# A change to a kernel

A Trainium2 kernel in raw Bass. Each change is traced through the code before it is run; then its result is given, and at the end why.

## The kernel

This version passes the check below. Lines that stand in the diff are not repeated here, as marked.

~~~python
# ... lines 1 to 3 stand in the diff
ALU = mybir.AluOpType
ACT = mybir.ActivationFunctionType
AX = mybir.AxisListType
F32 = mybir.dt.float32
F32R = mybir.dt.float32r
EPS = 1e-5
def regions(T):
    third = T // 3
    rest = T - 2 * third
    return (0, 0, third), (2 * third, third, rest), (third, third + rest, third)
def moe_lowrank_kernel(nc, xT_d, w_d, cols_d, rows_d, base_d, W2_d, b2_d, out_d):
    D, B, T = xT_d.shape
    NE = w_d.shape[0]
    E = NE - 1
    SHARED = E
    NC = w_d.shape[2] // (2 * D)
    H = NC * 128
    R, QD = b2_d.shape
    Q = QD // D
    REGIONS = regions(T)
    HEAD, PROP = REGIONS[0][2], REGIONS[1][2]
    SPAN = {0: (0, T), 1: (0, HEAD + PROP), 2: (HEAD, T), 3: (0, T), SHARED: (0, T)}
    HALVES = 2
# ... lines 27 to 32 stand in the diff
    STEP = 128 + HB
    def unit(i):
        u = i // NC
        return u // NE, ORDER[u % NE], i % NC, u
    with ExitStack() as ctx:
        def sb(name, shape, dt=F32):
            return ctx.enter_context(nc.sbuf_tensor(name, shape, dt))
        def pb(name):
            return ctx.enter_context(nc.psum_tensor(name, [128, 512], F32))
        def sem(name):
            return ctx.enter_context(nc.semaphore(name))
        xT = sb("xT", [128, B, T])
# ... lines 45 to 51 stand in the diff
        EB2 = EB1 + NE * NC
        BIAS1 = EB2 + NE
        GAMMA, BETA = BIAS1 + 1, BIAS1 + 2
        GW = BETA + 1
        TW = GW + 3 * E
        OWN = TW + 2 * E
        condT = cols[:, 0:B]
# ... lines 59 to 70 stand in the diff
        wide = sb("wide", [128, R * STEP], F32R)
        h = sb("h", [128, NH, 512])
        h_hi, h_lo = sb("h_hi", [128, NH, 512], F32R), sb("h_lo", [128, NH, 512], F32R)
        acc = sb("acc", [128, B, T])
        mid = sb("mid", [128, B, T])
        oT = sb("oT", [128, B, T])
        ones = sb("ones", [8, 128])
        sums = sb("sums", [128, 3, B])
        joint = sb("joint", [128, 3, B])
        pooled = sb("pooled", [128, 3, B])
        sil = sb("sil", [128, 4, B])
        mod_s = sb("mod_s", [8, 2 * E])
        lg = sb("lg", [8, 7, E])
        sc = sb("sc", [8, 6])
        cmp = sb("cmp", [8, E, 2, E])
        cmpm = sb("cmpm", [8, E, 2, E])
# ... lines 87 to 93 stand in the diff
        cT = sb("cT", [128, B])
        hc = sb("hc", [128, B])
        part = sb("part", [2 * HALF_ROWS, QD])
        lr = sb("lr", [2 * HALF_ROWS, Q, D])
# ... lines 98 to 103 stand in the diff
        x_in = [sem(f"x_in{i}") for i in range(HALVES)]
        w_in = [sem(f"w_in{k}") for k in range(2 * NE)]
        cols_in = sem("cols_in")
        rows_in = sem("rows_in")
        base_in = sem("base_in")
        W2_in = [sem(f"W2_in{c}") for c in range(2)]
        b2_in = sem("b2_in")
        out_done = sem("out_done")
        consts_ok = sem("consts_ok")
        rstd_ok = sem("rstd_ok")
        w_lo_pool = sem("w_lo_pool")
        W2_lo_ok = sem("W2_lo_ok")
        spread_ok = sem("spread_ok")
        cnT_ok = sem("cnT_ok")
        hpre_ok = sem("hpre_ok")
        logit_ok = sem("logit_ok")
        wbc_ok = sem("wbc_ok")
        adapt_ok = sem("adapt_ok")
        merge_ok = sem("merge_ok")
        z_ok = sem("z_ok")
        y_ok = sem("y_ok")
        mid_ok = sem("mid_ok")
# ... lines 126 to 132 stand in the diff
        hi_ok = sem("hi_ok")
        midg_ok = sem("midg_ok")
        ln_step = sem("ln_step")
        cn_ok = sem("cn_ok")
        cT_ok = sem("cT_ok")
        x1_hi = sem("x1_hi")
        x_lo_ok = sem("x_lo_ok")
        w_hi_ok = sem("w_hi_ok")
        w_lo_ok = sem("w_lo_ok")
        W2_hi_ok = sem("W2_hi_ok")
        pool_step = sem("pool_step")
# ... lines 144 to 149 stand in the diff
        xb_ok = sem("xb_ok")
        wide_ok = sem("wide_ok")
        part_ok = sem("part_ok")
        lr_ok = sem("lr_ok")
        merged = sem("merged")
        lo_ok = sem("lo_ok")
# ... lines 156 to 162 stand in the diff
            if k < DVE_LO:
                eng.wait_ge(w_lo_ok, k + 1)
            else:
                eng.wait_ge(w_lo_pool, k - DVE_LO + 1)
        def half(hf):
            return slice(hf * HB, (hf + 1) * HB)
        PIECES = ((0, HB), (HB, HB + HB // 2), (HB + HB // 2, B))
        MID_BANK = (S[0], S[1], Z[0])
        OUT_BANK = (S[2], Z[1], Z[2])
        block = ctx.enter_context(nc.Block())
        @block.sync
        def _(sp):
# ... lines 175 to 192 stand in the diff
            for n, (b0, b1) in enumerate(PIECES):
                sp.wait_ge(o_copied, n + 1)
                sp.dma_start(out_d[:, b0:b1, :], oT[:, b0:b1, :]).then_inc(out_done, 16)
# ... lines 196 to 211 stand in the diff
                                   ALU.subtract).then_inc(W2_lo_ok, 1)
            pool.wait_ge(lr_ok, 1)
            for k, q in ((0, 3), (1, 0)):
                pool.tensor_tensor(spread[:, k], lr[:, q, :].unsqueeze(1).broadcast_to([2 * HALF_ROWS, HB, D]),
                                   own.unsqueeze(2).broadcast_to([2 * HALF_ROWS, HB, D]),
# ... lines 217 to 233 stand in the diff
                n = HB * (hi - lo)
                act.wait_ge(z_ok, i + 1)
                if i >= NH:
                    act.wait_ge(lo_ok, i - NH + 1)
                b = EB1 + e * NC + c
                nc.scalar.activation(h[:, i % NH, 0:n], Z[i % NZ][:, 0:n], ACT.Gelu_apprx_tanh,
                                     bias=cols[:, b:b + 1]).then_inc(h_ok, 1)
            def hidden_hi(i):
                _, e, _, _ = unit(i)
                lo, hi = SPAN[e]
                n = HB * (hi - lo)
                act.wait_ge(h_ok, i + 1)
                if i >= NH:
                    act.wait_ge(y_ok, i - NH + 1)
                nc.scalar.activation(h_hi[:, i % NH, 0:n], h[:, i % NH, 0:n], ACT.Copy).then_inc(hi_ok, 1)
            for i in range(CHUNKS + 1):
                if i < CHUNKS:
                    gelu(i)
                if i >= 1:
                    hidden_hi(i - 1)
            for n, (b0, b1) in enumerate(PIECES):
                act.wait_ge(mid_ok, n + 1)
                nc.scalar.activation(mid[:, b0:b1, :].rearrange("p b t -> p (b t)"),
# ... lines 257 to 268 stand in the diff
                hf, e, c, _ = unit(i)
                lo, hi = SPAN[e]
                n = hi - lo
                if c == 0:
                    wait_split(pe, 2 * ORDER.index(e))
                    pe.wait_ge(x_lo_ok, hf + 1)
                if i >= NZ:
                    pe.wait_ge(h_ok, i - NZ + 1)
                o = Z[i % NZ][:, 0:HB * n].rearrange("p (b t) -> p b t", b=HB)
                xs = half(hf)
                ws = slice(c * 128, (c + 1) * 128)
                pe.matmul(o, w_hi[:, e, 0, ws], x_hi[:, xs, lo:hi], start=True, stop=False)
                pe.matmul(o, w_hi[:, e, 0, ws], x_lo[:, xs, lo:hi], start=False, stop=False)
                pe.matmul(o, w_lo[:, e, 0, ws], x_hi[:, xs, lo:hi], start=False, stop=True).then_inc(z_ok, 1)
            def y_product(i):
                _, e, c, u = unit(i)
                lo, hi = SPAN[e]
                n = HB * (hi - lo)
                if c == 0:
                    wait_split(pe, 2 * ORDER.index(e) + 1)
                    if u >= 2:
                        pe.wait_ge(acc_ok, u - 1)
                pe.wait_ge(lo_ok, i + 1)
                o = Y[u % 2][:, 0:n]
                s = i % NH
                ws = slice(c * 128, (c + 1) * 128)
                pe.matmul(o, w_hi[:, e, 1, ws], h_hi[:, s, 0:n], start=(c == 0), stop=False)
# ... lines 296 to 302 stand in the diff
                pe.wait_ge(pool_step, 7)
                for k in range(3):
                    pe.matmul(S[0][0:8, 0:E], pooled[:, k, :], gw[:, k, :], start=(k == 0), stop=False)
                pe.matmul(S[0][0:8, 0:E], ones[0:1, 0:8], gate_b, start=False, stop=True).then_inc(logit_ok, 1)
            def spread_weights():
                pe.wait_ge(wdiag_ok, 1)
                pe.matmul(S[1][:, 0:B * E], ones[:], wdiag[:].rearrange("p b e -> p (b e)"),
# ... lines 310 to 316 stand in the diff
                    pe.matmul(S[0][:], ws, W2_hi[:, r, :], start=(r == 0), stop=False)
                    mm = pe.matmul(S[0][:], ws, W2_lo[:, r, :], start=False, stop=(r == R - 1))
                if r1 == R:
                    mm.then_inc(adapt_ok, 1)
            def merge(m):
                hf, kind = m % 2, m // 2
                rr = slice(hf * HALF_ROWS, (hf + 1) * HALF_ROWS)
                pe.wait_ge(spread_ok, kind + 1)
                if m == 0:
                    pe.wait_ge(wbc_copied, 1)
                elif m == 1:
                    pe.wait_ge(hc_ok, 1)
                else:
                    pe.wait_ge(merged, m - 1)
                pe.matmul(S[1 + m % 2][:], lr[rr, 2 - kind, :], spread[rr, kind].rearrange("p b n -> p (b n)"),
                          start=True, stop=True).then_inc(merge_ok, 1)
            def mid_product(n):
                b0, b1 = PIECES[n]
                if n == 0:
                    pe.wait_ge(acc_ok, NE)
                    pe.wait_ge(lr_ok, 1)
                    pe.wait_ge(merged, 2)
                elif n == 1:
                    pe.wait_ge(acc_early, 1)
                    pe.wait_ge(merged, 3)
                else:
                    pe.wait_ge(acc_ok, HALVES * NE)
                for b in range(b0, b1):
                    j = b - b0
                    mm = pe.matmul(MID_BANK[n][:, j * T:(j + 1) * T], WM[:, b, :], acc[:, b, :], start=True, stop=True)
                mm.then_inc(mid_ok, 1)
            def out_product(n):
                b0, b1 = PIECES[n]
                pe.wait_ge(midg_ok, n + 1)
                pe.wait_ge(merged, 4)
                for b in range(b0, b1):
# ... lines 353 to 386 stand in the diff
                xs = half(hf)
                if hf == 0:
                    dve.wait_ge(x0_hi, 1)
                else:
                    dve.wait_ge(x_in[1], 16)
                    nc.vector.tensor_copy(x_hi[:, xs, :], xT[:, xs, :]).then_inc(x1_hi, 1)
                    dve.wait_ge(x1_hi, 1)
                nc.vector.tensor_tensor(x_lo[:, xs, :], xT[:, xs, :], x_hi[:, xs, :].bitcast(F32),
                                        ALU.subtract).then_inc(x_lo_ok, 1)
            def adaptive_hi(r):
                dve.wait_ge(W2_in[r // (R // 2)], 16)
                nc.vector.tensor_copy(W2_hi[:, r, :], W2[:, r, :]).then_inc(W2_hi_ok, 1)
            def layer_norm():
                dve.wait_ge(rows_in, 16)
                nc.vector.bn_stats(stats[:], cond).then_inc(ln_step, 1)
                dve.wait_ge(ln_step, 1)
                nc.vector.bn_aggr(mv[:, 0:2], stats[:]).then_inc(ln_step, 1)
                dve.wait_ge(ln_step, 2)
                nc.vector.tensor_scalar(mv[:, 2:3], mv[:, 1:2], EPS, None, ALU.add).then_inc(ln_step, 1)
            def normed():
                dve.wait_ge(rstd_ok, 1)
                nc.vector.tensor_scalar(cn[:], cond, mv[:, 0:1], mv[:, 3:4], ALU.subtract, ALU.mult).then_inc(cn_ok, 1)
            def affine_cond():
                dve.wait_ge(cols_in, 16)
                dve.wait_ge(cnT_ok, 1)
                nc.vector.tensor_scalar(cT[:], S[1][:, 0:B], cols[:, GAMMA:GAMMA + 1], cols[:, BETA:BETA + 1],
                                        ALU.mult, ALU.add).then_inc(cT_ok, 1)
            def silu():
                dve.wait_ge(exp_sil, 1)
                nc.vector.tensor_scalar(sil[:, 1, :], sil[:, 0, :], 1.0, None, ALU.add).then_inc(sil_step, 1)
                dve.wait_ge(sil_step, 1)
                nc.vector.reciprocal(sil[:, 2, :], sil[:, 1, :]).then_inc(sil_step, 1)
                dve.wait_ge(sil_step, 2)
                nc.vector.tensor_tensor(sil[:, 3, :], sil[:, 2, :], condT, ALU.mult).then_inc(sil_step, 1)
            def pool_tokens():
                dve.wait_ge(x_in[0], 16)
                dve.wait_ge(x_in[1], 16)
                for g, (_, p0, n) in enumerate(REGIONS):
                    nc.vector.tensor_reduce(sums[:, g, :], xT[:, :, p0:p0 + n], AX.X, ALU.add).then_inc(pool_step, 1)
                dve.wait_ge(pool_step, 3)
                nc.vector.tensor_tensor(joint[:, 1:3, :], sums[:, 0:3:2, :],
                                        sums[:, 1, :].unsqueeze(1).broadcast_to([128, 2, B]),
                                        ALU.add).then_inc(pool_step, 1)
                dve.wait_ge(pool_step, 4)
                nc.vector.tensor_tensor(joint[:, 0, :], joint[:, 1, :], sums[:, 2, :], ALU.add).then_inc(pool_step, 1)
                nc.vector.tensor_scalar(pooled[:, 1:3, :], joint[:, 1:3, :], 1.0 / (HEAD + PROP), None,
                                        ALU.mult).then_inc(pool_step, 1)
                dve.wait_ge(pool_step, 6)
                nc.vector.tensor_scalar(pooled[:, 0, :], joint[:, 0, :], 1.0 / T, None, ALU.mult).then_inc(pool_step, 1)
            def gate_logits():
                dve.wait_ge(logit_ok, 1)
# ... lines 438 to 453 stand in the diff
                nc.vector.tensor_tensor(cmp[:, :, 0, :], p_j, p_e, ALU.is_ge).then_inc(gate_step, 1)
                nc.vector.tensor_tensor(cmp[:, :, 1, :], p_j, p_e, ALU.is_gt).then_inc(gate_step, 1)
                dve.wait_ge(gate_step, 7)
                nc.vector.tensor_tensor(cmpm[:], cmp[:], order_mask, ALU.mult).then_inc(gate_step, 1)
                dve.wait_ge(gate_step, 8)
                nc.vector.tensor_reduce(lg[:, 4, :], cmpm[:].rearrange("p e t j -> p e (t j)"), AX.X,
                                        ALU.add).then_inc(gate_step, 1)
                dve.wait_ge(gate_step, 9)
# ... lines 462 to 467 stand in the diff
                nc.vector.reciprocal(sc[:, 5:6], sc[:, 4:5]).then_inc(gate_step, 1)
                dve.wait_ge(gate_step, 12)
                nc.vector.tensor_scalar(lg[:, 6, :], lg[:, 5, :], sc[:, 5:6], None, ALU.mult).then_inc(gate_step, 1)
                dve.wait_ge(gate_step, 13)
                nc.vector.tensor_tensor(wdiag[:], lg[:, 6, :].unsqueeze(1).broadcast_to([8, B, E]),
                                        ident.unsqueeze(2).broadcast_to([8, B, E]), ALU.mult).then_inc(wdiag_ok, 1)
            def region_bias():
                def weight(e):
                    return wbc[:, :, e]
                def bias(e):
                    return cols[:, EB2 + e:EB2 + e + 1]
                dve.wait_ge(wbc_ok, 1)
                nc.vector.tensor_copy(wbc[:].rearrange("p b e -> p (b e)"), S[1][:, 0:B * E]).then_inc(wbc_copied, 1)
                dve.wait_ge(wbc_copied, 1)
                nc.vector.tensor_scalar(br[:, 3, :], weight(0), bias(0), bias(SHARED), ALU.mult,
                                        ALU.add).then_inc(br_step, 1)
                dve.wait_ge(br_step, 1)
                nc.vector.scalar_tensor_tensor(out=br[:, 4, :], in0=weight(3), scalar=bias(3), in1=br[:, 3, :],
                                               op0=ALU.mult, op1=ALU.add).then_inc(br_step, 1)
                dve.wait_ge(br_step, 2)
                nc.vector.scalar_tensor_tensor(out=br[:, 0, :], in0=weight(1), scalar=bias(1), in1=br[:, 4, :],
                                               op0=ALU.mult, op1=ALU.add).then_inc(br_step, 1)
                nc.vector.scalar_tensor_tensor(out=br[:, 2, :], in0=weight(2), scalar=bias(2), in1=br[:, 4, :],
                                               op0=ALU.mult, op1=ALU.add).then_inc(br_step, 1)
# ... lines 492 to 504 stand in the diff
                n = HB * (hi - lo)
                s = i % NH
                dve.wait_ge(hi_ok, i + 1)
                if i >= NH:
                    dve.wait_ge(y_ok, i - NH + 1)
                nc.vector.tensor_tensor(h_lo[:, s, 0:n], h[:, s, 0:n], h_hi[:, s, 0:n].bitcast(F32),
                                        ALU.subtract).then_inc(lo_ok, 1)
            def accumulate(u):
                hf, e = u // NE, ORDER[u % NE]
                lo, hi = SPAN[e]
                n = hi - lo
                dve.wait_ge(y_ok, NC * (u + 1))
                y = Y[u % 2]
                if e == SHARED:
                    dve.wait_ge(xb_ok, 3 * (hf + 1))
                    a = acc[:, half(hf), :].rearrange("p b t -> p (b t)")
                    nc.vector.tensor_tensor(a, y[:], a, ALU.add).then_inc(acc_ok, 1)
                    return
                dve.wait_ge(acc_ok, u)
                for j in range(HB):
                    b = hf * HB + j
                    ins = nc.vector.scalar_tensor_tensor(
                        out=acc[:, b, lo:hi], in0=y[:, j * n:(j + 1) * n], scalar=wbc[:, b, e:e + 1],
                        in1=acc[:, b, lo:hi], op0=ALU.mult, op1=ALU.add)
                    if u == HALVES * NE - 1 and b == PIECES[1][1] - 1:
                        ins.then_inc(acc_early, 1)
# ... lines 531 to 537 stand in the diff
                src = hc[:].rearrange("p (h j) -> p h j", h=HALVES).unsqueeze(1).broadcast_to([128, R, HALVES, HB])
                nc.vector.tensor_copy(place(0), src).then_inc(wide_ok, 1)
                dve.wait_ge(wide_ok, 1)
                nc.vector.tensor_tensor(place(1), src, place(0).bitcast(F32), ALU.subtract).then_inc(wide_ok, 1)
            def adaptive_biased():
                dve.wait_ge(adapt_ok, 1)
                dve.wait_ge(b2_in, 32)
                nc.vector.tensor_tensor(part[:], S[0][64:128, :], b2[:], ALU.add).then_inc(part_ok, 1)
                dve.wait_ge(part_ok, 1)
                nc.vector.tensor_tensor(lr[:].rearrange("p q d -> p (q d)"), S[0][0:64, :], part[:],
                                        ALU.add).then_inc(lr_ok, 1)
# ... lines 549 to 554 stand in the diff
            def result(n):
                b0, b1 = PIECES[n]
                dve.wait_ge(o_ok, n + 1)
                nc.vector.scalar_tensor_tensor(
                    out=oT[:, b0:b1, :].rearrange("p b t -> p (b t)"),
# ... lines 560 to 593 stand in the diff
           L0_cond_ew2, L0_cond_eb2, L0_cond_sw1, L0_cond_sb1, L0_cond_sw2, L0_cond_sb2, L1_cond_base_up,
           L1_cond_base_down, L1_cond_ln_gamma, L1_cond_ln_beta, L1_cond_W1, L1_cond_bias1, L1_cond_W2,
           L1_cond_bias2):
    import numpy as np
    import concourse.bacc as bacc
    from concourse import mybir as _mybir
    from concourse.bass_utils import run_bass_kernel_spmd
    x = np.asarray(x)
    B, T, D = x.shape
    E, _, H = L0_cond_ew1.shape
    Q = 4
    R = L1_cond_W2.shape[1] // (Q * D)
    f = x.dtype
    spans = [slice(t0, t0 + n) for t0, _, n in regions(T)]
    xT = np.transpose(x, (2, 0, 1))
    xT = np.concatenate([xT[:, :, s] for s in spans], axis=2)
    first = np.concatenate([L0_cond_ew1, np.asarray(L0_cond_sw1)[None]])
    second = np.concatenate([L0_cond_ew2, np.asarray(L0_cond_sw2)[None]])
    second = second.reshape(E + 1, H // 128, 128, D).transpose(0, 2, 1, 3).reshape(E + 1, 128, H * D // 128)
    w = np.concatenate([first, second], axis=2)
    eb1 = np.concatenate([L0_cond_eb1, np.asarray(L0_cond_sb1)[None]]).reshape(-1, 128).T
    eb2 = np.concatenate([L0_cond_eb2, np.asarray(L0_cond_sb2)[None]]).T
    three = np.stack([L1_cond_bias1, L1_cond_ln_gamma, L1_cond_ln_beta], axis=1)
    gw = np.asarray(L0_cond_gate_w).reshape(3, D, E).transpose(1, 0, 2).reshape(D, 3 * E)
    hb = B // 2
# ... lines 619 to 625 stand in the diff
        order[:, e, 1, e + 1:] = 1
    biases = np.zeros((8, 3 * E), f)
# ... lines 628 to 634 stand in the diff
    arrays, args = {}, []
    for name, a in (("xT", xT), ("w", w), ("cols", cols), ("rows", rows), ("base", base), ("W2", W2), ("b2", b2)):
        arrays[f"in_{name}"] = np.ascontiguousarray(a)
        args.append(nc.dram_tensor(f"in_{name}", a.shape, _mybir.dt.from_np(a.dtype), kind="ExternalInput").ap())
    out = nc.dram_tensor("out_0", xT.shape, _mybir.dt.from_np(f), kind="ExternalOutput").ap()
    moe_lowrank_kernel(nc, *args, out)
    r = run_bass_kernel_spmd(nc, [arrays], core_ids=[0])
    oT = r.results[0]["out_0"]
    back = np.concatenate([oT[:, :, p0:p0 + n] for _, p0, n in sorted(regions(T))], axis=2)
    return np.ascontiguousarray(np.transpose(back, (1, 2, 0)))
~~~

## The check

Each version is built for the chip and then run in the instruction-level simulator with its race detector on. The run must end, and the outputs must be finite and agree with the reference within bounds. A version can fail by a data race, a semaphore race, a deadlock, NaN or inf, wrong values, a read of memory that it has not written, or a refusal by the build. The simulator fills memory that was never written with NaN and refuses most reads of bytes that still belong to an earlier tile. The race detector takes semaphore waits and drains, with what follows from them, as order. Queue order serves between TensorE's matmuls and transposes, except in the row-tile case below; on another engine it does not order a compute instruction's write after an earlier compute instruction's read, whatever the distance. It also counts as data races, when nothing orders them, two engines on one PSUM bank and 32-partition quadrant, reads included; two matmuls from different row tiles of one tiling mode into one bank and quadrant; and two Pool instructions in which different Q7 cores both read or both write the same 16 partitions, the cores being counted from each operand's start partition. A wait on an engine's compute instruction covers its earlier compute instructions. Most reads of SBUF or PSUM bytes last written under another tensor's name are refused, padding included.

## Change 1, to the kernel above

~~~diff
--- before.py
+++ after.py
@@ -1,3 +1,4 @@
+import math
 from contextlib import ExitStack
 import concourse.bass as bass
 from concourse import mybir
@@ -27,6 +28,7 @@
     HB = B // HALVES
     ORDER = (SHARED, 0, 3, 1, 2)
     CHUNKS = HALVES * NE * NC
+    WARM = 7
     LAG = 3
     NZ, NH = 3, 5
     HALF_ROWS = HB * R
@@ -45,7 +47,7 @@
         w = sb("w", [128, NE, 2, H])
         cols = sb("cols", [128, cols_d.shape[1]])
         rows = sb("rows", [8, rows_d.shape[1]])
-        base = sb("base", [128, 3, 128])
+        base = sb("base", [128, 2, 128])
         W2 = sb("W2", [128, R, QD])
         b2 = sb("b2", [2 * HALF_ROWS, QD])
         EB1 = B
@@ -59,12 +61,13 @@
         gw = cols[:, GW:TW].rearrange("p (k e) -> p k e", k=3)
         tw = cols[:, TW:OWN]
         own = cols[0:2 * HALF_ROWS, OWN:OWN + HB]
+        W1 = cols[:, OWN + HB:OWN + HB + 128]
         cond = rows[:, 0:128]
         gate_b = rows[0:1, 128:128 + E]
         time_b = rows[0:1, 128 + E:128 + 3 * E]
         ident = rows[:, 128 + 3 * E:128 + 3 * E + 8]
         order_mask = rows[:, 136 + 3 * E:136 + 3 * E + 2 * E * E].rearrange("p (e t j) -> p e t j", e=E, t=2)
-        down, upT, W1 = base[:, 0, :], base[:, 1, :], base[:, 2, :]
+        down, upT = base[:, 0, :], base[:, 1, :]
         w_hi, w_lo = sb("w_hi", [128, NE, 2, H], F32R), sb("w_lo", [128, NE, 2, H], F32R)
         x_hi, x_lo = sb("x_hi", [128, B, T], F32R), sb("x_lo", [128, B, T], F32R)
         W2_hi, W2_lo = sb("W2_hi", [128, R, QD], F32R), sb("W2_lo", [128, R, QD], F32R)
@@ -87,7 +90,7 @@
         wdiag = sb("wdiag", [8, B, E])
         wbc = sb("wbc", [128, B, E])
         br = sb("br", [128, 5, B])
-        half_neg = sb("half_neg", [8, 1])
+        powers = sb("powers", [128, 1 + B + E])
         stats = sb("stats", [8, 6])
         mv = sb("mv", [8, 4])
         cn = sb("cn", [8, 128])
@@ -98,6 +101,7 @@
         spread = sb("spread", [2 * HALF_ROWS, 2, HB, D])
         WM = sb("WM", [128, B, 128])
         WO = sb("WO", [128, B, 128])
+        half_neg, inv_e, base_e = powers[0:8, 0:1], powers[:, 1:1 + B], powers[0:8, 1 + B:1 + B + E]
         Z = [pb(f"Z{i}") for i in range(NZ)]
         Y = [pb(f"Y{i}") for i in range(2)]
         S = [pb(f"S{i}") for i in range(3)]
@@ -126,7 +130,6 @@
         o_ok = sem("o_ok")
         exp_sil = sem("exp_sil")
         x0_hi = sem("x0_hi")
-        w0_hi = sem("w0_hi")
         hc_ok = sem("hc_ok")
         exp_ok = sem("exp_ok")
         h_ok = sem("h_ok")
@@ -144,6 +147,8 @@
         sil_step = sem("sil_step")
         gate_step = sem("gate_step")
         nmax_ok = sem("nmax_ok")
+        shifted_ok = sem("shifted_ok")
+        logits_read = sem("logits_read")
         wdiag_ok = sem("wdiag_ok")
         wbc_copied = sem("wbc_copied")
         br_step = sem("br_step")
@@ -156,7 +161,7 @@
         acc_ok = sem("acc_ok")
         acc_early = sem("acc_early")
         o_copied = sem("o_copied")
-        DVE_LO = 2
+        DVE_LO = 1
         def w_part(tile, k):
             return tile[:, ORDER[k // 2], k % 2, :]
         def wait_split(eng, k):
@@ -175,18 +180,18 @@
             def load_w(k):
                 e, f = ORDER[k // 2], k % 2
                 sp.dma_start(w[:, e, f, :], w_d[e, :, f * H:(f + 1) * H]).then_inc(w_in[k], 16)
+            sp.dma_start(rows[:], rows_d).then_inc(rows_in, 16)
             sp.dma_start(xT[:, half(0), :], xT_d[:, half(0), :]).then_inc(x_in[0], 16)
             load_w(0)
-            sp.dma_start(rows[:], rows_d).then_inc(rows_in, 16)
             sp.dma_start(cols[:], cols_d).then_inc(cols_in, 16)
+            load_w(1)
+            sp.dma_start(xT[:, half(1), :], xT_d[:, half(1), :]).then_inc(x_in[1], 16)
+            for k in range(2, 2 * NE):
+                load_w(k)
+            for c in range(2):
+                rs = slice(c * R // 2, (c + 1) * R // 2)
+                sp.dma_start(W2[:, rs, :], W2_d[:, rs, :]).then_inc(W2_in[c], 16)
             sp.dma_start(base[:], base_d).then_inc(base_in, 16)
-            sp.dma_start(xT[:, half(1), :], xT_d[:, half(1), :]).then_inc(x_in[1], 16)
-            for k in range(1, 2 * NE):
-                load_w(k)
-                if k == 5:
-                    for c in range(2):
-                        rs = slice(c * R // 2, (c + 1) * R // 2)
-                        sp.dma_start(W2[:, rs, :], W2_d[:, rs, :]).then_inc(W2_in[c], 16)
             for hf in range(HALVES):
                 sp.dma_start(b2[hf * HALF_ROWS:(hf + 1) * HALF_ROWS, :],
                              b2_d.unsqueeze(1).broadcast_to([R, HB, QD])).then_inc(b2_in, 16)
@@ -196,16 +201,37 @@
             sp.wait_ge(out_done, 16 * len(PIECES))
         @block.gpsimd
         def _(pool):
-            pool.memset(half_neg[:], -0.5).then_inc(consts_ok, 1)
+            pool.memset(wide[:].bitcast(F32), 0.0).then_inc(consts_ok, 1)
+            pool.memset(half_neg, -0.5).then_inc(consts_ok, 1)
+            pool.memset(inv_e, math.exp(-1)).then_inc(consts_ok, 1)
+            pool.memset(base_e, math.e).then_inc(consts_ok, 1)
             pool.memset(ones[:], 1.0).then_inc(consts_ok, 1)
-            pool.memset(wide[:].bitcast(F32), 0.0).then_inc(consts_ok, 1)
             pool.wait_ge(ln_step, 3)
-            pool.wait_ge(consts_ok, 1)
-            pool.tensor_tensor(mv[:, 3:4], mv[:, 2:3], half_neg[:], ALU.pow).then_inc(rstd_ok, 1)
-            for k in range(DVE_LO, 2 * NE):
-                pool.wait_ge(w_hi_ok, k)
+            pool.wait_ge(consts_ok, 4)
+            pool.tensor_tensor(mv[:, 3:4], mv[:, 2:3], half_neg, ALU.pow).then_inc(rstd_ok, 1)
+            pool.wait_ge(cols_in, 16)
+            pool.tensor_tensor(sil[:, 0, :], inv_e, condT, ALU.pow).then_inc(exp_sil, 1)
+            def weight_lo(k):
+                pool.wait_ge(w_hi_ok, k + 1)
                 pool.tensor_tensor(w_part(w_lo, k), w_part(w, k), w_part(w_hi, k).bitcast(F32),
                                    ALU.subtract).then_inc(w_lo_pool, 1)
+            def x_plus_bias(hf):
+                xs = half(hf)
+                for g, (_, p0, n) in enumerate(REGIONS):
+                    pool.tensor_tensor(acc[:, xs, p0:p0 + n], xT[:, xs, p0:p0 + n],
+                                       br[:, g, xs].unsqueeze(2).broadcast_to([128, HB, n]),
+                                       ALU.add).then_inc(xb_ok, 1)
+            for k in range(DVE_LO, 4):
+                weight_lo(k)
+            pool.wait_ge(shifted_ok, 1)
+            pool.tensor_tensor(lg[:, 2, :], base_e, lg[:, 0, :], ALU.pow).then_inc(exp_ok, 1)
+            weight_lo(4)
+            weight_lo(5)
+            pool.wait_ge(br_step, 5)
+            x_plus_bias(0)
+            for k in range(6, 2 * NE):
+                weight_lo(k)
+            x_plus_bias(1)
             for r in range(R):
                 pool.wait_ge(W2_hi_ok, r + 1)
                 pool.tensor_tensor(W2_lo[:, r, :], W2[:, r, :], W2_hi[:, r, :].bitcast(F32),
@@ -217,17 +243,11 @@
                                    ALU.mult).then_inc(spread_ok, 1)
         @block.scalar
         def _(act):
-            act.wait_ge(cols_in, 16)
-            nc.scalar.activation(sil[:, 0, :], condT, ACT.Exp, scale=-1.0).then_inc(exp_sil, 1)
             act.wait_ge(x_in[0], 16)
             nc.scalar.activation(x_hi[:, half(0), :], xT[:, half(0), :], ACT.Copy).then_inc(x0_hi, 1)
-            act.wait_ge(w_in[0], 16)
-            nc.scalar.activation(w_part(w_hi, 0), w_part(w, 0), ACT.Copy).then_inc(w0_hi, 1)
+            act.wait_ge(cols_in, 16)
             act.wait_ge(hpre_ok, 1)
             nc.scalar.activation(hc[:], S[2][:, 0:B], ACT.Gelu, bias=cols[:, BIAS1:BIAS1 + 1]).then_inc(hc_ok, 1)
-            act.wait_ge(nmax_ok, 1)
-            nc.scalar.activation(lg[:, 2, :], lg[:, 1, :], ACT.Exp, bias=sc[:, 0:1],
-                                 accum_out=sc[:, 1:2]).then_inc(exp_ok, 1)
             def gelu(i):
                 _, e, c, _ = unit(i)
                 lo, hi = SPAN[e]
@@ -257,12 +277,16 @@
                                      MID_BANK[n][:, 0:(b1 - b0) * T], ACT.Gelu).then_inc(midg_ok, 1)
         @block.tensor
         def _(pe):
+            def warm_up():
+                pe.wait_ge(consts_ok, 1)
+                for _ in range(WARM):
+                    pe.matmul(Y[0][:], wide[:, 0:128], wide[:, 0:512], start=True, stop=True)
             def cond_turned():
                 pe.wait_ge(rows_in, 16)
                 pe.wait_ge(cn_ok, 1)
                 pe.transpose(S[1][:, 0:B], cn[:], ident).then_inc(cnT_ok, 1)
             def cond_hidden():
-                pe.wait_ge(base_in, 16)
+                pe.wait_ge(cols_in, 16)
                 pe.wait_ge(cT_ok, 1)
                 pe.matmul(S[2][:, 0:B], W1, cT[:], start=True, stop=True).then_inc(hpre_ok, 1)
             def z_product(i):
@@ -296,7 +320,7 @@
                 pe.matmul(o, w_lo[:, e, 1, ws], h_hi[:, s, 0:n], start=False, stop=False)
                 pe.matmul(o, w_hi[:, e, 1, ws], h_lo[:, s, 0:n], start=False, stop=(c == NC - 1)).then_inc(y_ok, 1)
             def logits():
-                pe.wait_ge(consts_ok, 3)
+                pe.wait_ge(consts_ok, 5)
                 pe.wait_ge(sil_step, 3)
                 pe.matmul(S[0][0:8, 8:8 + 2 * E], sil[:, 3, :], tw, start=True, stop=False)
                 pe.matmul(S[0][0:8, 8:8 + 2 * E], ones[0:1, 0:8], time_b, start=False, stop=True)
@@ -310,7 +334,7 @@
                           start=True, stop=True).then_inc(wbc_ok, 1)
             def adaptive(r0, r1):
                 pe.wait_ge(wide_ok, 2)
-                pe.wait_ge(nmax_ok, 1)
+                pe.wait_ge(logits_read, 1)
                 for r in range(r0, r1):
                     pe.wait_ge(W2_lo_ok, r + 1)
                     ws = wide[:, r * 128:(r + 1) * 128]
@@ -353,34 +377,33 @@
                     j = b - b0
                     mm = pe.matmul(OUT_BANK[n][:, j * T:(j + 1) * T], WO[:, b, :], mid[:, b, :], start=True, stop=True)
                 mm.then_inc(o_ok, 1)
-            side = {2: [logits], 4: [spread_weights],
-                    20: [lambda: adaptive(0, 2)], 21: [lambda: adaptive(2, 4)],
-                    22: [lambda: adaptive(4, 6)], 23: [lambda: adaptive(6, 8)],
-                    26: [lambda: merge(0)], 27: [lambda: merge(1)], 28: [lambda: merge(2)], 29: [lambda: merge(3)],
-                    32: [lambda: mid_product(0)]}
+            side = {2: [logits], 7: [spread_weights],
+                    18: [lambda: adaptive(0, 2)], 19: [lambda: adaptive(2, 4)],
+                    20: [lambda: adaptive(4, 6)], 21: [lambda: adaptive(6, 8)],
+                    28: [lambda: merge(0)], 29: [lambda: merge(1)], 32: [lambda: merge(2)], 33: [lambda: merge(3)],
+                    36: [lambda: mid_product(0)]}
+            warm_up()
             cond_turned()
             cond_hidden()
             for i in range(CHUNKS + LAG):
+                if i < CHUNKS:
+                    z_product(i)
                 for job in side.get(i, []):
                     job()
-                if i < CHUNKS:
-                    z_product(i)
                 if i >= LAG:
                     y_product(i - LAG)
+            out_product(0)
             mid_product(1)
             mid_product(2)
-            for n in range(len(PIECES)):
-                out_product(n)
+            out_product(1)
+            out_product(2)
         @block.vector
         def _(dve):
             def weight_hi(k):
                 dve.wait_ge(w_in[k], 16)
                 nc.vector.tensor_copy(w_part(w_hi, k), w_part(w, k)).then_inc(w_hi_ok, 1)
             def weight_lo(k):
-                if k == 0:
-                    dve.wait_ge(w0_hi, 1)
-                else:
-                    dve.wait_ge(w_hi_ok, k)
+                dve.wait_ge(w_hi_ok, k + 1)
                 nc.vector.tensor_tensor(w_part(w_lo, k), w_part(w, k), w_part(w_hi, k).bitcast(F32),
                                         ALU.subtract).then_inc(w_lo_ok, 1)
             def x_lo_part(hf):
@@ -438,16 +461,21 @@
                 nc.vector.tensor_copy(mod_s[:], S[0][0:8, 8:8 + 2 * E]).then_inc(gate_step, 1)
                 dve.wait_ge(gate_step, 1)
                 nc.vector.scalar_tensor_tensor(out=lg[:, 0, :], in0=mod_s[:, 0:E], scalar=1.0, in1=S[0][0:8, 0:E],
-                                               op0=ALU.add, op1=ALU.mult).then_inc(gate_step, 1)
+                                               op0=ALU.add, op1=ALU.mult).then_inc(logits_read, 1)
+                dve.wait_ge(logits_read, 1)
+                nc.vector.tensor_tensor(lg[:, 1, :], lg[:, 0, :], mod_s[:, E:2 * E], ALU.add).then_inc(gate_step, 1)
                 dve.wait_ge(gate_step, 2)
-                nc.vector.tensor_tensor(lg[:, 1, :], lg[:, 0, :], mod_s[:, E:2 * E], ALU.add).then_inc(gate_step, 1)
+                nc.vector.tensor_reduce(sc[:, 0:1], lg[:, 1, :], AX.X, ALU.max, negate=True).then_inc(nmax_ok, 1)
+                dve.wait_ge(nmax_ok, 1)
+                nc.vector.tensor_scalar(lg[:, 0, :], lg[:, 1, :], sc[:, 0:1], None, ALU.add).then_inc(shifted_ok, 1)
+            def gate_softmax():
+                dve.wait_ge(exp_ok, 1)
+                nc.vector.tensor_reduce(sc[:, 1:2], lg[:, 2, :], AX.X, ALU.add).then_inc(gate_step, 1)
                 dve.wait_ge(gate_step, 3)
-                nc.vector.tensor_reduce(sc[:, 0:1], lg[:, 1, :], AX.X, ALU.max, negate=True).then_inc(nmax_ok, 1)
-            def gate_weights():
-                dve.wait_ge(exp_ok, 1)
                 nc.vector.reciprocal(sc[:, 2:3], sc[:, 1:2]).then_inc(gate_step, 1)
                 dve.wait_ge(gate_step, 4)
                 nc.vector.tensor_scalar(lg[:, 3, :], lg[:, 2, :], sc[:, 2:3], None, ALU.mult).then_inc(gate_step, 1)
+            def gate_largest():
                 dve.wait_ge(gate_step, 5)
                 p_j = lg[:, 3, :].unsqueeze(1).broadcast_to([8, E, E])
                 p_e = lg[:, 3, :].unsqueeze(2).broadcast_to([8, E, E])
@@ -462,6 +490,7 @@
                 nc.vector.scalar_tensor_tensor(out=lg[:, 5, :], in0=lg[:, 4, :], scalar=1.5, in1=lg[:, 3, :],
                                                op0=ALU.is_lt, op1=ALU.mult,
                                                accum_out=sc[:, 3:4]).then_inc(gate_step, 1)
+            def gate_weights():
                 dve.wait_ge(gate_step, 10)
                 nc.vector.tensor_scalar(sc[:, 4:5], sc[:, 3:4], 1e-8, None, ALU.add).then_inc(gate_step, 1)
                 dve.wait_ge(gate_step, 11)
@@ -492,13 +521,6 @@
                 dve.wait_ge(br_step, 4)
                 nc.vector.scalar_tensor_tensor(out=br[:, 1, :], in0=weight(2), scalar=bias(2), in1=br[:, 0, :],
                                                op0=ALU.mult, op1=ALU.add).then_inc(br_step, 1)
-            def x_plus_bias(hf):
-                xs = half(hf)
-                dve.wait_ge(br_step, 5)
-                for g, (_, p0, n) in enumerate(REGIONS):
-                    nc.vector.tensor_tensor(acc[:, xs, p0:p0 + n], xT[:, xs, p0:p0 + n],
-                                            br[:, g, xs].unsqueeze(2).broadcast_to([128, HB, n]),
-                                            ALU.add).then_inc(xb_ok, 1)
             def hidden_lo(i):
                 _, e, _, _ = unit(i)
                 lo, hi = SPAN[e]
@@ -531,7 +553,7 @@
                 ins.then_inc(acc_ok, 1)
             def widen():
                 dve.wait_ge(hc_ok, 1)
-                dve.wait_ge(consts_ok, 3)
+                dve.wait_ge(consts_ok, 1)
                 v = wide[:].rearrange("p (r k) -> p r k", k=STEP)
                 def place(part):
                     return v[:, :, 64 * part:64 * part + 64].rearrange("p r (h s) -> p r h s", h=HALVES)[:, :, :, 0:HB]
@@ -549,6 +571,7 @@
             def merge_out(m):
                 hf, kind = m % 2, m // 2
                 dst, fixed = ((WM, down), (WO, upT))[kind]
+                dve.wait_ge(base_in, 16)
                 dve.wait_ge(merge_ok, m + 1)
                 nc.vector.tensor_tensor(dst[:, half(hf), :], S[1 + m % 2][:].rearrange("p (b n) -> p b n", b=HB),
                                         fixed.unsqueeze(1).broadcast_to([128, HB, 128]), ALU.add).then_inc(merged, 1)
@@ -560,34 +583,37 @@
                     in0=acc[:, b0:b1, :].rearrange("p b t -> p (b t)"), scalar=2.0,
                     in1=OUT_BANK[n][:, 0:(b1 - b0) * T], op0=ALU.mult, op1=ALU.add).then_inc(o_copied, 1)
             layer_norm()
+            normed()
             x_lo_part(0)
-            normed()
+            weight_hi(0)
+            affine_cond()
             weight_lo(0)
-            affine_cond()
             silu()
             weight_hi(1)
             pool_tokens()
-            weight_lo(1)
-            gate_logits()
             weight_hi(2)
-            gate_weights()
-            weight_hi(3)
-            side = {0: [lambda: weight_hi(4)], 1: [lambda: weight_hi(5)], 2: [widen], 4: [region_bias],
-                    5: [lambda: x_plus_bias(0), lambda: weight_hi(6)], 6: [lambda: weight_hi(7)],
-                    8: [lambda: x_lo_part(1)], 9: [lambda: weight_hi(8)], 10: [lambda: weight_hi(9)],
-                    15: [lambda: x_plus_bias(1)], 23: [adaptive_biased]}
+            side = {0: [lambda: weight_hi(3)], 1: [gate_logits], 2: [widen, lambda: weight_hi(4)],
+                    3: [gate_softmax, lambda: weight_hi(5)], 4: [gate_largest], 5: [gate_weights],
+                    6: [lambda: weight_hi(6)], 7: [region_bias], 8: [lambda: weight_hi(7)],
+                    10: [lambda: weight_hi(8)], 11: [lambda: weight_hi(9)],
+                    9: [lambda: x_lo_part(1)], 23: [adaptive_biased],
+                    28: [lambda: merge_out(0)], 29: [lambda: merge_out(1)],
+                    32: [lambda: merge_out(2)], 33: [lambda: merge_out(3)]}
             for r in range(R):
-                side.setdefault(11 + r, []).append(lambda r=r: adaptive_hi(r))
-            for m in range(4):
-                side.setdefault(26 + m, []).append(lambda m=m: merge_out(m))
+                side.setdefault(12 + r, []).append(lambda r=r: adaptive_hi(r))
+            add_at = {NC * (u + 1) - 1 + LAG: u for u in range(HALVES * NE)}
+            del add_at[NC - 1 + LAG]
+            add_at[2 * NC] = 0
             for i in range(CHUNKS + LAG):
                 if i < CHUNKS:
                     hidden_lo(i)
                 for job in side.get(i, []):
                     job()
-                last = i - LAG
-                if last >= 0 and last % NC == NC - 1:
-                    accumulate(last // NC)
+                if i in add_at and i < CHUNKS - 1:
+                    accumulate(add_at[i])
+                if i == CHUNKS - 1:
+                    accumulate(HALVES * NE - 2)
+            accumulate(HALVES * NE - 1)
             for n in range(len(PIECES)):
                 result(n)
 def kernel(x, cond_1024, L0_cond_gate_w, L0_cond_gate_b, L0_cond_time_w, L0_cond_time_b, L0_cond_ew1, L0_cond_eb1,
@@ -619,7 +645,7 @@
     own = np.zeros((128, hb), f)
     for p in range(2 * hb * R):
         own[p, p % hb] = 1
-    cols = np.concatenate([np.asarray(cond_1024).T, eb1, eb2, three, gw, L0_cond_time_w, own], axis=1)
+    cols = np.concatenate([np.asarray(cond_1024).T, eb1, eb2, three, gw, L0_cond_time_w, own, L1_cond_W1], axis=1)
     order = np.zeros((8, E, 2, E), f)
     for e in range(E):
         order[:, e, 0, :e] = 1
@@ -628,7 +654,7 @@
     biases[0, :E] = L0_cond_gate_b
     biases[0, E:] = L0_cond_time_b
     rows = np.concatenate([cond_1024, biases, np.eye(8, dtype=f), order.reshape(8, -1)], axis=1)
-    base = np.stack([L1_cond_base_down, np.asarray(L1_cond_base_up).T, L1_cond_W1], axis=1)
+    base = np.stack([L1_cond_base_down, np.asarray(L1_cond_base_up).T], axis=1)
     W2 = np.asarray(L1_cond_W2).reshape(128, Q * D, R).transpose(0, 2, 1)
     b2 = np.asarray(L1_cond_bias2).reshape(Q * D, R).T
     nc = bacc.Bacc("TRN2", target_bir_lowering=False, num_devices=1)
~~~

### Trace

1. Inventory, in the diff's order.
 - `import math`; `WARM = 7`; `base` shrinks to 2 slabs and `W1` moves to the end of `cols`; `half_neg` becomes a part of `powers`, beside `inv_e` and `base_e`.
 - `w0_hi` goes; `shifted_ok` and `logits_read` arrive; `DVE_LO` becomes 1.
 - SP reorders loads. Pool gains two pow operations, `x_plus_bias` and reordered `weight_lo`. ACT loses both Exp calls and one weight copy.
 - PE gains `warm_up` on `Y[0]`, takes `z_product` before side jobs, uses new side slots, and moves `out_product(0)` before `mid_product(1)`.
 - DVE splits the gate, renumbers `gate_step`, moves side jobs, adds a `base_in` wait, and schedules `accumulate` through `add_at`.
 - Host arrays `cols` and `base` follow.

2. Sizes. `merge` fills a 512-column bank with HB*D columns. The adaptive weights are 128 wide over `R`, and `rows` has 8 batch rows, so B=8, HB=4, D=128, R=8. `ORDER` has five entries, so NE=5 and E=4. NC is not printed as a number; CHUNKS = 2*5*NC = 10*NC. The PE side key 36 runs only if 10*NC+3 > 36, so NC >= 4. With NC=4, CHUNKS=40 and the trips are 0..42. NC <= 3 is taken up in step 9.

3. `cols` and `base`. `W1 = cols[:, OWN + HB:OWN + HB + 128]`; the host appends `L1_cond_W1` directly after `own`, whose width is hb. `cond_hidden` waits `cols_in`. `base` is stacked as two, and `merge_out` waits `base_in` before using `down` or `upT`. These close.

4. Pool constants. The order is wide, half_neg, inv_e, base_e, ones: counts 1 to 5 on one engine. The pows wait for `consts_ok` 4, `logits` waits for 5, and `widen` and `warm_up` wait for 1. All operands are SBUF, start at partition 0 and match in shape: `inv_e` [128,8] with `condT`, `base_e` [8,4] with `lg[:, 0, :]`. exp(-1)**c is exp(-c), so the silu is intact.
 Could `widen` overwrite `wide` while the warm-up matmuls read it? `widen` waits `hc_ok`, which follows `hpre_ok` from a PE instruction after the warm-up; a wait on an engine's compute instruction covers its earlier compute instructions. Closed. `Y[0]` is rewritten later by the same PE queue.

5. Gate counts. `mod_s` 1, `lg[:,1]` 2, the sum 3, reciprocal 4, `lg[:,3]` 5, two compares 6 and 7, then 8, 9, 10, and `gate_weights` waits 10, 11, 12, 13. `lg[:,0]` is rewritten only after `nmax_ok`, which lies behind its reader. `adaptive` waits `logits_read`, the last read of `S[0]` by the gate. Closed.

6. Weights. `weight_hi` is issued 0,1,2, then at trips 0,2,3,6,8,10,11, in rising k. Pool's `weight_lo(k)` waits `w_hi_ok` k+1, and `wait_split` for k >= 1 waits `w_lo_pool` k. Pool stops at `shifted_ok` (DVE trip 1) after k=3, which needs `weight_hi(3)` at trip 0. It then stops at `br_step` 5 (trip 7); PE's `z_product(12)` needs k=6 only later. PE's `logits` comes after `z_product(2)`, before any `y_product`, so DVE trip 1 is served. No cycle appears.
 `x_plus_bias` on Pool has no `x_in` wait, but `br_step` 5 lies behind `pool_tokens`, which waited both halves. Closed.

7. Tail of PE. `mid_product(0)` at trip 36 needs `acc_ok` 5, `lr_ok` and `merged` 2, all earlier on DVE. `out_product(0)` needs `midg_ok` 1 and `merged` 4; ACT reaches the first `mid` after its chunk loop. This leaves the `acc_ok` counts to test.

8. `accumulate` schedule, NC=4. Keys are 4*(u+1)-1+3 = 4u+6: u=0 at 6, u=1 at 10, u=2 at 14, u=7 at 34, u=8 at 38, u=9 at 42. `del add_at[6]`, then `add_at[8] = 0`.
 - Trip 8: `accumulate(0)` waits `y_ok` 4 and `xb_ok` 3. Served.
 - Trip 22: `accumulate(4)`, waiting `y_ok` 20. Served; `acc_ok` becomes 5.
 - Trip 38: the test is `if i in add_at and i < CHUNKS - 1`. 38 < 39 is true, so `accumulate(8)` runs and `acc_ok` becomes 9.
 - Trip 39: `if i == CHUNKS - 1: accumulate(HALVES * NE - 2)` runs `accumulate(8)` again.
 - Trip 42: 42 < 39 is false; `accumulate(9)` runs after the loop.
 Does one guard exclude the other? No: they exclude only key 39, and u=8 has key 38. Unit 8 is therefore issued twice.

9. The NC assumption. For general NC the key of u=8 is 9*NC+2, below 10*NC-1 for every NC >= 4, so the duplicate stays. For NC <= 3, `merge(3)` at 33 and `mid_product(0)` at 36 never run, and `out_product(0)` would wait for ever. No NC lets the printed schedule work, and NC=4 (H=512) fits the slots such as 2*NC=8 directly after `region_bias` at 7.

10. Order around the second `accumulate(8)`. It waits `y_ok` 36 and `acc_ok` 8, both met before the first call of unit 8 finishes. It reads and writes `acc[:, b, lo:hi]`, which the first call wrote. Does `hidden_lo(39)` between them supply order? It waits `hi_ok` 40 and `y_ok` 35; these lead through `z_product(39)` to at most `lo_ok` 36 from DVE trip 35, before trip 38. So nothing orders the second read after the first write. The Trainium skill's VectorE page says the pipeline drain does not make a same-engine read-after-write safe.

11. Consequences further on. `accumulate(9)` waits `acc_ok` 9, which the first call of unit 8 already gave, so it is not ordered behind the second either. The second call raises `acc_ok` to 10. `mid_product(2)` waits `acc_ok` `HALVES * NE` = 10, which no longer covers `accumulate(9)`. `acc_early` fires at b=5, so PE may read `acc` for b=6 and 7 while DVE still writes them. Even without a race, expert `ORDER[3]` = 1 would be added twice for the second half: wrong values.

12. Weighing. The sync chains of steps 3 to 7 close. The duplicated `accumulate(8)` gives an unordered read-after-write on `acc` on every schedule, then a PE/DVE race, and only after that wrong numbers. The race detector should meet the `acc` conflict first. The residue is that values are reported instead, or a hang under a smaller NC. The forecast is a data race.

Verdict before the run: it fails with a data race (chance of passing: 5 in 100).

### Result

The version failed with a data race.

~~~text
RaceCondition: Single-core race (core 0)
READ(acc) without proper synchronization with prior op WRITE(acc) which is DVE instruction #134, but this READ is only synchronized with DVE instructions through #130.
Prior Instruction I-1130 : DVE TensorScalarPtr wait:S[acc_ok]>=8 out=[dt.float32@acc_set+512:[[1024, 128], [1, 86]]] in=[dt.float32@Y0_set:[[512, 128], [1, 86]], dt.float32@wbc_set+17:[[32, 128], [1, 1]], dt.float32@acc_set+512:[[1024, 128], [1, 86]]] op0=AluOpType.mult reverse0=False op1=AluOpType.add reverse1=False apply_transpose=False is_tensor_scalar_addr=False is_scalar_tensor_tensor=True is_tensor_tensor_scan=False negate_second_output=False 
Current Instruction I-1139 : DVE TensorScalarPtr wait:S[acc_ok]>=8 out=[dt.float32@acc_set+512:[[1024, 128], [1, 86]]] in=[dt.float32@Y0_set:[[512, 128], [1, 86]], dt.float32@wbc_set+17:[[32, 128], [1, 1]], dt.float32@acc_set+512:[[1024, 128], [1, 86]]] op0=AluOpType.mult reverse0=False op1=AluOpType.add reverse1=False apply_transpose=False is_tensor_scalar_addr=False is_scalar_tensor_tensor=True is_tensor_tensor_scan=False negate_second_output=False 
~~~

## Trying a fix

Steps 8 and 10 found it: WRITE I-1130 (#134) and READ I-1139 are both `accumulate(8)`, at `acc_set+512`, 86 wide, from `Y0_set`, waiting `acc_ok` 8; order reaches only #130. Unit 8 must run once; trip 39 is its explicit place, so the guard should exclude key 38.

~~~diff
--- before.py
+++ after.py
@@ -610,5 +610,5 @@
                 for job in side.get(i, []):
                     job()
-                if i in add_at and i < CHUNKS - 1:
+                if i in add_at and i < CHUNKS - 2:
                     accumulate(add_at[i])
                 if i == CHUNKS - 1:
~~~

Keys 8 to 34 still pass the guard; 38 and 42 do not, so units 8 and 9 each run once. `acc_ok` ends at 10, covering unit 9 for `mid_product(2)`. Unit 8 now follows `hidden_lo(39)`, which needs only `y_ok` 35, while `y_product(36)` needs `acc_ok` 8 from unit 7, so no cycle appears. The remaining risk is a fault elsewhere in this large change that the race hid. Chance of passing: 93 in 100.

The patched version passed the check.

The pass confirms that issuing unit 8 once, at trip 39, ends the race; the patched version was not run on a chip. The patch cures the fault and gives up no part of the change, and the printed lines show no other place to mend. In the forecast, "needs only `y_ok` 35" is false: `hidden_lo(39)` also waits `hi_ok` 40. That leads back to `z_product(39)`, issued before `y_product(36)`, so still no cycle appears.

## Why change 1 failed

The deciding rule comes from the check: a DVE read of bytes that an earlier DVE operation wrote needs a semaphore wait or drain. Before the change the test on `last` called `accumulate` once per unit, and `acc_ok` at `u` ordered each routed unit behind the one before.

The result on a chip would be wrong: expert 1 is added twice for the second half. Whether the race itself would show there is less certain: the Trainium skill's VectorE page says the DRAIN does not make a same-engine read-after-write safe, but also that one intervening DVE op removed the stale read it measured, and four DVE operations stand between the two blamed instructions (j=1 to 3 and `hidden_lo(39)`).

The trace in hindsight. The forecast of the trace was right. Step 8 decided it by finding unit 8 issued twice, and step 10 gave the missing order; its `lo_ok` 36, from `hidden_lo(35)`, agrees with #130, since `hidden_lo` 36 to 38 stand between that and #134.

One remark in step 8 is false: "they exclude only key 39". The guard `i < CHUNKS - 1` refuses every key from 39 up, so key 42 too, as the same step uses for unit 9. The finding stands.

The result bears out E=4 and a span of 86 for unit 8. Step 11's faults, `acc_ok` reaching 10 early and the double addition, were not reported: the message came first. The patched version has neither, since unit 8 runs once there.

To carry over. When a schedule table is combined with a guard and separate special calls, compute every key and list which unit each trip runs, checking that each unit is issued exactly once. A repeated accumulation also advances the counting semaphore that later waits rely on.
